# A change to a kernel

A Trainium2 kernel in Tile for eight cores. Each change is traced through the code before it is run; then its result is given, and at the end why.

## The inputs

From the reference program:

~~~python
kernel_name = 'mk_sandwich_d1_jaxref_r4_623ace'
~~~

The reference program's inputs, by name, type and shape, before any split over the cores:

~~~text
L0_attn_x: bfloat16 [2, 2048, 256]
L0_attn_ln1_g: bfloat16 [256]
L0_attn_ln1_b: bfloat16 [256]
L0_attn_ln2_g: bfloat16 [256]
L0_attn_ln2_b: bfloat16 [256]
L0_attn_time_decay: bfloat16 [256]
L0_attn_time_first: bfloat16 [256]
L0_attn_time_mix_k: bfloat16 [256]
L0_attn_time_mix_v: bfloat16 [256]
L0_attn_time_mix_r: bfloat16 [256]
L0_attn_att_Wk: bfloat16 [256, 256]
L0_attn_att_Wv: bfloat16 [256, 256]
L0_attn_att_Wr: bfloat16 [256, 256]
L0_attn_att_Wo: bfloat16 [256, 256]
L0_attn_cm_k: bfloat16 [256]
L0_attn_cm_r: bfloat16 [256]
L0_attn_ffn_Wk: bfloat16 [1024, 256]
L0_attn_ffn_Wr: bfloat16 [256, 256]
L0_attn_ffn_Wv: bfloat16 [256, 1024]
L0_ffn_ln1_g: bfloat16 [256]
L0_ffn_ln1_b: bfloat16 [256]
L0_ffn_ln2_g: bfloat16 [256]
L0_ffn_ln2_b: bfloat16 [256]
L0_ffn_Wq: bfloat16 [256, 256]
L0_ffn_Wk: bfloat16 [256, 256]
L0_ffn_Wv: bfloat16 [256, 256]
L0_ffn_Wo: bfloat16 [256, 256]
L0_ffn_Wg: bfloat16 [256, 8]
L0_ffn_W1: bfloat16 [8, 256, 1024]
L0_ffn_b1: bfloat16 [8, 1024]
L0_ffn_W2: bfloat16 [8, 1024, 256]
L0_ffn_b2: bfloat16 [8, 256]
~~~

## The kernel

This version passes the check below. Parts that the changes do not touch are left out, as marked.

~~~python
# ... lines 1 to 4 stand in the diff
HB = mybir.dt.bfloat16
FH = mybir.dt.float16
AF = mybir.ActivationFunctionType
ALU = mybir.AluOpType
AX = mybir.AxisListType
PSUM = bass.MemoryType.PSUM
EPS = 1e-5
GAMMA = 3.4
L_LO, L_HI = 1e-28, 1e30
NEG = -1e38
def input_shard_spec():
    return {}
def _tables():
    tab = np.zeros((8, 26), np.float32)
    for pid in range(8):
        b, r = divmod(pid, 4)
        for R in range(8):
            rb, rr = divmod(R, 4)
            ok = rb == b and rr < r
            tab[pid, R] = 512.0 * (r - 1 - rr) if ok else 0.0
            tab[pid, 8 + R] = 1.0 if ok else 0.0
            tab[pid, 16 + R] = 0.0 if ok else NEG
        tab[pid, 24] = 1.0 if r else 0.0
        tab[pid, 25] = 0.0 if r else NEG
    return tab
def kernel(tc, ins, outs):
    nc = tc.nc
    out = outs[0]
    A = lambda n: ins["L0_attn_" + n]
    B = lambda n: ins["L0_ffn_" + n]
# ... lines 35 to 53 stand in the diff
        ph = (pid * 512 + 4095) & 4095
        ph2 = (pid * 512 + 4094) & 4095
# ... lines 56 to 98 stand in the diff
        def bn(pool, src, n, P=128, tag=""):
            mv = pool.tile([P, n, 2], F, name="mv" + tag)
            for i in range(n):
                st = pool.tile([P, 6], F, name="st" + tag, bufs=4)
                V.bn_stats(st[:], src(i))
                V.bn_aggr(mv[:, i, :], st[:])
            return mv
        def rstd(pool, mv, n, scale, bias, P=128, tag=""):
            r = pool.tile([P, n], F, name="rs" + tag)
            S.activation(r[:], mv[:, :, 1], AF.Ln, scale=scale, bias=bcol(bias)[:P, :])
            S.activation(r[:], r[:], AF.Exp, scale=-0.5)
            return r
        bc = {}
        def bcol(v):
            if v not in bc:
                t = cp.tile([128, 1], F, name="bc%d" % len(bc))
                V.memset(t[:], v)
                bc[v] = t
            return bc[v]
        E1 = EPS * EPS
# ... lines 119 to 157 stand in the diff
                        n = min(4, nrow - r0)
                        t = pp.tile([128, 512], HB, name="tw", bufs=2, tag="tp")
# ... lines 160 to 209 stand in the diff
            V.memset(ppx[:, :, 0:1], NEG)
            V.tensor_scalar(ppx[:, :, 1:2], kS[:, :, 0:1], hmask, hneg, op0=ALU.mult, op1=ALU.add)
            V.tensor_scalar(aax[:, :, 1:2], vS[:, :, 0:1], hmask, None, op0=ALU.mult)
            for ot in range(2):
                V.tensor_copy(bbx[:, ot, 1:2], hmask)
            e1 = ap.tile([128, 2, 511], F, name="e1")
            e2 = ap.tile([128, 2, 511], F, name="e2")
            e2v = ap.tile([128, 2, 511], F, name="e2v")
# ... lines 218 to 228 stand in the diff
            sm = ap.tile([128, 3, 2], F, name="smr")
            V.tensor_copy(sm[:], st[:, :, :, 512])
            sall = ap.tile([128, 8, 3, 2], F, name="sall")
            with tc.collective(replica_groups=ALL, shared_outs=[sall[:]], sems=1) as cc:
# ... lines 233 to 247 stand in the diff
            V.tensor_copy(b1T[:], b1p[:])
# ... lines 249 to 296 stand in the diff
            for ot in range(2):
                T.matmul(psx[0:1, :256], lhsT=rw[:, ot, 0:1], rhs=woT[:, ot, :], start=ot == 0, stop=ot == 1)
            V.tensor_add(x1h[:], psx[0:1, :256], x0h[0:1, :])
            for i in range(4):
                ps = mm()
                for ot in range(2):
                    T.matmul(ps[:, :256], lhsT=rw[:, ot, 1 + i * 128:1 + (i + 1) * 128], rhs=woT[:, ot, :], start=ot == 0, stop=ot == 1)
                V.tensor_add(x1[:, i, :], ps[:, :256], x0[:, i, :])
            mv2h = bn(ap, lambda i: x1h[:, :], 1, P=1, tag="h")
            mv2 = bn(ap, lambda i: x1[:, i, :], 4, tag="a")
            t2h = rstd(ap, mv2h, 1, 1.0, EPS, P=1, tag="h2")
            t2 = rstd(ap, mv2, 4, 1.0, EPS, tag="a2")
            z2 = ap.tile([128, 4, 256], FH, name="zz")
            z2h = ap.tile([1, 256], FH, name="z2h")
            V.tensor_scalar(z2h[:], x1h[:], mv2h[:, 0, 0:1], t2h[:], op0=ALU.subtract, op1=ALU.mult)
            for i in range(4):
                V.tensor_scalar(z2[:, i, :], x1[:, i, :], mv2[:, i, 0:1], t2[:, i:i + 1], op0=ALU.subtract, op1=ALU.mult)
            xcT = ap.tile([128, 2, 513], FH, name="xcT")
            zt = tp()
            zth = pp.tile([128, 2, 2], FH, name="sm", bufs=1)
            for ct in range(2):
                T.transpose(zth[:, ct, 0:1], z2h[:, ct * 128:(ct + 1) * 128], identh[0:1, 0:1])
                for i in range(4):
                    T.transpose(zt[:, ct, i * 128:(i + 1) * 128], z2[:, i, ct * 128:(ct + 1) * 128], identh[:])
            for ct in range(2):
# ... lines 322 to 343 stand in the diff
                for ct in range(2):
                    T.matmul(ps[:, :256], lhsT=xr2[:, ct, i * 128:(i + 1) * 128], rhs=frT[:, ct, :], start=ct == 0, stop=ct == 1)
                V.tensor_scalar(sg[:, i, :], ps[:, :256], -40.0, None, op0=ALU.max)
                S.activation(sg[:, i, :], sg[:, i, :], AF.Exp, scale=-1.0)
                S.activation(sg[:, i, :], sg[:, i, :], AF.Ln, bias=bcol(1.0)[:, :])
                S.activation(sg[:, i, :], sg[:, i, :], AF.Exp, scale=-1.0)
            x2 = ap.tile([128, 4, 256], F, name="x2")
            for i in range(4):
                ps = mm()
                for h in range(8):
                    T.matmul(ps[:, :256], lhsT=kk[:, h, i * 128:(i + 1) * 128], rhs=fvT[:, h, :], start=h == 0, stop=h == 7)
                V.tensor_mul(x2[:, i, :], ps[:, :256], sg[:, i, :])
                V.tensor_add(x2[:, i, :], x2[:, i, :], x1[:, i, :])
            mv3 = bn(ap, lambda i: x2[:, i, :], 4, tag="a")
            t3 = rstd(ap, mv3, 4, 1.0, EPS, tag="a1")
            for i in range(4):
                V.tensor_scalar(y[:, i, :], x2[:, i, :], mv3[:, i, 0:1], t3[:, i:i + 1], op0=ALU.subtract, op1=ALU.mult)
                V.tensor_add(y[:, i, :], y[:, i, :], xo[:, i, :])
            mv4 = bn(ap, lambda i: y[:, i, :], 4, tag="a")
            t4 = rstd(ap, mv4, 4, 1 + EPS, E1, tag="a2")
            t5 = rstd(ap, mv4, 4, 1.0, EPS, tag="a1")
            z4 = ap.tile([128, 4, 256], FH, name="zz")
            for i in range(4):
                V.tensor_scalar(z4[:, i, :], y[:, i, :], mv4[:, i, 0:1], t4[:, i:i + 1], op0=ALU.subtract, op1=ALU.mult)
            for i in range(4):
                G.tensor_scalar(z0[:, i, :], y[:, i, :], mv4[:, i, 0:1], t5[:, i:i + 1], op0=ALU.subtract, op1=ALU.mult)
            wkg = ap.tile([128, 2, 256], FH, name="wkg")
            for ct in range(2):
                G.tensor_scalar(wkg[:, ct, :], wk[:, ct, :], par(11, ct), 0.0, op0=ALU.mult, op1=ALU.add)
            zt = tp()
            for ct in range(2):
                for i in range(4):
                    T.transpose(zt[:, ct, i * 128:(i + 1) * 128], z4[:, i, ct * 128:(ct + 1) * 128], identh[:])
            zT = ap.tile([128, 2, 512], FH, name="zT")
            hT = ap.tile([128, 2, 512], FH, name="hT")
            for ct in range(2):
                S.copy(zT[:, ct, :], zt[:, ct, :])
# ... lines 381 to 388 stand in the diff
                for ct in range(2):
                    T.matmul(ps[:], lhsT=wkg[:, ct, hl * 128:(hl + 1) * 128], rhs=zT[:, ct, :], start=ct == 0, stop=ct == 1)
                V.tensor_copy(ks[:, hl, :], ps[:])
                S.activation(sqk[:, hl, :], ps[:], AF.Square)
            for hl in range(2):
                ps = mm()
                for ct in range(2):
                    T.matmul(ps[:], lhsT=wq[:, ct, hl * 128:(hl + 1) * 128], rhs=hT[:, ct, :], start=ct == 0, stop=ct == 1)
                V.tensor_scalar(qs[:, hl, :], ps[:], 0.25, None, op0=ALU.mult)
                S.activation(sqq[:, hl, :], ps[:], AF.Square, scale=0.25)
            for i in range(4):
                ps = mm()
                for ct in range(2):
                    T.matmul(ps[:, :256], lhsT=hT[:, ct, i * 128:(i + 1) * 128], rhs=wv[:, ct, :], start=ct == 0, stop=ct == 1)
                src = ps[:, :256].rearrange("p (h s d) -> p s h d", h=2, s=8)
                V.tensor_copy(vs[:, :, i, :].rearrange("p s (h d) -> p s h d", h=2), src)
            nk = ap.tile([8, 2], F, name="nk")
            cs = ap.tile([8, 2, 512], F, name="cs")
            csh = ap.tile([8, 2, 512], FH, name="csh")
            for hl in range(2):
                ps = mm()
                T.matmul(ps[0:8, :], lhsT=ind8t[:], rhs=sqk[:, hl, :], start=True, stop=True)
                V.reduce_sum(nk[:, hl:hl + 1], ps[0:8, :], axis=AX.X)
                V.tensor_scalar(nk[:, hl:hl + 1], nk[:, hl:hl + 1], GAMMA * GAMMA / (512.0 * 16.0), None, op0=ALU.mult)
                ps = mm()
# ... lines 414 to 440 stand in the diff
        for e in range(8):
            G.dma_start(out=w1[:, e], in_=B("W1")[e, :, :].rearrange("(n p) f -> p n f", p=128))
            G.dma_start(out=w2[:, e], in_=B("W2")[e, :, :].rearrange("(n p) d -> p n d", p=128))
        Va = wp.tile([128, 8, 4, 2, 32], FH, name="Va")
        V.memset(Va[:], 1.0)
        V.tensor_copy(Va[:, :, :, :, 0:16], Vr[:].rearrange("p r i (h d) -> p r i h d", h=2))
        onesh = wp.tile([128, 1], FH, name="onesh")
        V.memset(onesh[:], 1.0)
        of = out[:, :, :].rearrange("b t c -> (b t) c")
        def attend(bp, good):
            pools = []
            def ms(dt=F):
                return pools[-1].tile([128, 512], dt, name="ms" if dt == F else "mh", bufs=2 if len(pools) == 1 else 8, tag="ms")
            def post(rd, acc):
# ... lines 455 to 459 left out
                with tc.collective(replica_groups=ALL, shared_outs=[cl[:]], sems=1) as cc:
                    for s_ in range(2):
                        for hl in range(2):
                            o = 32 * hl + 16 * s_
                            cc.remote_dma_broadcast_einops(cl[:, s_, hl, :], ac[o:o + 16], remote_sem=cc.sems[0],
                                                           rearrange="R d S t -> S (R d) t")
                    cc.wait_inc(cc.sems[0], 64, acquire=[cl[:]])
                yield 2
                if good is not None:
                    gd = bp.tile([128, 2, 128], F, name="gd", bufs=2)
                    V.tensor_scalar(gd[:], cl[:, 1], L_LO, None, op0=ALU.is_ge)
                    V.scalar_tensor_tensor(gd[:], cl[:, 1], L_HI, gd[:], op0=ALU.is_le, op1=ALU.mult, accum_out=good[:, rd:rd + 1])
# ... lines 472 to 479 left out
                for hl in range(2):
                    T.matmul(ps[:, :256], lhsT=cn[:, hl, :], rhs=wo[:, hl, :], start=hl == 0, stop=hl == 1)
                V.tensor_add(xb[:], ps[:, :256], z0[:, rd, :])
                mv = bn(bp, lambda i: xb[:], 1, tag="e")
                yield 1
                t6 = rstd(bp, mv, 1, 1.0, EPS, tag="e")
                z5 = bp.tile([128, 256], FH, name="z5", bufs=2)
                V.tensor_scalar(z5[:], xb[:], mv[:, 0, 0:1], t6[:], op0=ALU.subtract, op1=ALU.mult)
                yield 2
                zt = ms(FH)
# ... lines 490 to 504 left out
                V.tensor_scalar(wt[:], lgs[:], srt[:, 0:1], None, op0=ALU.subtract)
                yield 1
                S.activation(wt[:], wt[:], AF.Exp)
                V.scalar_tensor_tensor(wt[:], lgs[:], srt[:, 1:2], wt[:], op0=ALU.is_ge, op1=ALU.mult, accum_out=ws[:])
                V.reciprocal(ws[:], ws[:])
                V.tensor_scalar(wt[:], wt[:], ws[:], None, op0=ALU.mult)
# ... lines 511 to 514 left out
                T.transpose(wtT[0:8, 0:128], wth[:], identh[:])
                wts = bp.tile([8, 128], FH, name="wts", bufs=2)
                V.tensor_copy(wts[:], wtT[0:8, 0:128])
                if last and good is not None:
                    with tc.collective(replica_groups=ALL, shared_outs=[goods[:]], sems=1) as cc:
                        cc.remote_dma_broadcast_einops(goods[:].rearrange("p r s -> p r s"), good[:], remote_sem=cc.sems[0], repeat="R p f -> S p R f")
                        cc.wait_inc(cc.sems[0], 16, acquire=[goods[:]])
# ... lines 522 to 524 left out
                    T.matmul(gp[0:1, 0:32], lhsT=onesh[:], rhs=gh[:], start=True, stop=True)
                    gs = bp.tile([1, 1], F, name="gs")
                    V.reduce_sum(gs[:], gp[0:1, 0:32], axis=AX.X)
                    V.tensor_scalar(flag[:], gs[:], 8 * 128 * 1024.0, None, op0=ALU.not_equal)
                yp = ms()
                T.matmul(yp[:, :256], lhsT=wts[:], rhs=b2t[:], start=True, stop=True)
# ... lines 531 to 533 left out
                for f4 in range(16):
                    ps = ms()[:].rearrange("p (k t) -> p k t", k=4)
                    for k in range(4):
                        e, f = divmod(4 * f4 + k, 8)
                        for ct in range(2):
                            T.matmul(ps[:, k, :], lhsT=w1[:, e, ct, f * 128:(f + 1) * 128], rhs=xt[:, ct, :], start=ct == 0, stop=ct == 1)
                    V.tensor_add(hp[:, 4 * f4:4 * f4 + 4, :], ps, b1T[:, 4 * f4:4 * f4 + 4].unsqueeze(2).to_broadcast([128, 4, 128]))
                    if f4 % 4:
                        yield 1
                yield 1
                order = [0, 1, 2, 3, 4, 5, 6, 7] if last else [6, 7, 0, 1, 2, 3, 4, 5]
                step = 1 if last else 2
# ... lines 546 to 552 stand in the diff
                    for f in range(8):
                        T.matmul(yp[:, :256], lhsT=h1[:, 8 * e + f, :], rhs=w2[:, e, f, :], start=f == 0, stop=f == 7)
                    V.scalar_tensor_tensor(xb[:], yp[:, :256], wt[:, e:e + 1], xb[:], op0=ALU.mult, op1=ALU.add)
                mv = bn(bp, lambda i: xb[:], 1, tag="f")
                yield 4
                t7 = rstd(bp, mv, 1, 1.0, EPS, tag="f")
                ob = bp.tile([128, 256], HB, name="ob", bufs=2)
                V.tensor_scalar(xb[:], xb[:], mv[:, 0, 0:1], t7[:], op0=ALU.subtract, op1=ALU.mult)
                V.tensor_add(ob[:], xb[:], y[:, rd, :])
                oall = bp.tile([128, 8, 256], HB, name="oall", bufs=2)
                with tc.collective(replica_groups=ALL, shared_outs=[oall[:]], sems=1) as cc:
                    cc.remote_dma_broadcast_einops(oall[:], ob[:], remote_sem=cc.sems[0], repeat="R p f -> S p R f")
                    cc.wait_inc(cc.sems[0], 16, acquire=[oall[:]])
                o4 = of.rearrange("(r i p) c -> i p r c", r=8, p=128)
                for h in range(2):
                    SY.dma_start(out=o4[rd, :, 4 * h:4 * h + 4, :], in_=oall[:, 4 * h:4 * h + 4, :])
            units = [(rd, kt, b, hl) for rd in range(4) for kt in range(16) for b in range(2) for hl in range(2)]
# ... lines 570 to 574 left out
            def av(g, pt):
                for i, (rd, kt, b, hl) in enumerate(g):
                    if (kt, b, hl) == (0, 0, 0):
                        accs[rd] = pp.tile([128, 512], F, name="acc", bufs=1)
                    j = 32 * (2 * b + hl)
                    T.matmul(accs[rd][j:j + 32, :], lhsT=Va[:, 4 * b + kt // 4, kt % 4, hl, :], rhs=pt[:, i, :],
                             start=kt == 0, stop=kt == 15)
                    if (kt, b, hl) == (15, 1, 1):
                        t_ = post(rd, accs[rd])
                        bg.append([next(t_), t_])
            with tc.tile_pool(name="tps", bufs=1, space=PSUM) as pp, tc.manual_schedule(engines={mybir.EngineType.PE, mybir.EngineType.Activation}):
                pools.append(pp)
                for n, g in enumerate(groups):
                    nb = 2 if n % 2 else 3
                    sp = pp.tile([128, nb, 512], F, name="spB" if n % 2 else "spA", bufs=1)
                    for i, (rd, kt, b, hl) in enumerate(g):
                        j = 32 * (2 * b + hl)
                        T.matmul(sp[:, i, :], lhsT=Kt[j:j + 32, 4 * b + kt // 4, (kt % 4) * 128:(kt % 4 + 1) * 128],
                                 rhs=Qt[j:j + 32, 4 * b:4 * b + 4, rd * 128:(rd + 1) * 128], start=True, stop=True)
# ... lines 594 to 606 left out
            with tc.tile_pool(name="eps", bufs=1, space=PSUM) as pp:
# ... lines 608 to 614 left out
        with tc.tile_pool(name="tp", bufs=1) as bp:
            attend(bp, good)
        bad = nc.values_load(flag[0:1, 0:1], min_val=0, max_val=1)
        with tc.If(bad != 0):
            with tc.tile_pool(name="fb", bufs=1) as fb, tc.tile_pool(name="fbs", bufs=1, space=PSUM) as fp:
# ... lines 620 to 636 left out
            with tc.tile_pool(name="tp2", bufs=1) as bp:
                attend(bp, None)
~~~

## The check

Each version is built for the chip and then run in the instruction-level simulator with its race detector on. The run must end, and the outputs must be finite and agree with the reference within bounds. A version can fail by a data race, a semaphore race, a deadlock, NaN or inf, wrong values, a read of memory that it has not written, or a refusal by the build. The simulator fills memory that was never written with NaN and refuses most reads of bytes that still belong to an earlier tile. Tile gives a tile its slot at its first write; tiles of one tag take their slots in the order in which the code first writes them, while other ready work may be reordered; a deadlock over slots is found when the kernel is built. The race detector takes semaphore waits and drains, with what follows from them, as order. Queue order serves between TensorE's matmuls and transposes, except in the row-tile case below; on another engine it does not order a compute instruction's write after an earlier compute instruction's read, whatever the distance. It also counts as data races, when nothing orders them, two engines on one PSUM bank and 32-partition quadrant, reads included; two matmuls from different row tiles of one tiling mode into one bank and quadrant; and two Pool instructions in which different Q7 cores both read or both write the same 16 partitions, the cores being counted from each operand's start partition. A wait on an engine's compute instruction covers its earlier compute instructions. Most reads of SBUF or PSUM bytes last written under another tensor's name are refused, padding included.

## Change 1, to the kernel above

~~~diff
--- before.py
+++ after.py
@@ -1,4 +1,5 @@
 import contextlib
+import ml_dtypes
 import numpy as np
 from concourse import bass, mybir
 F = mybir.dt.float32
@@ -35,19 +36,28 @@
     ALL = [list(range(8))]
     V, S, G, T, SY = nc.vector, nc.scalar, nc.gpsimd, nc.tensor, nc.sync
     pid = SY.partition_id()
-    S.preload_act_table_set("natural_log_exp_and_others")
     c_tab = nc.inline_tensor(_tables(), name="c_tab")
     eye = np.eye(128, dtype=np.float32)
-    c_eyeh = nc.inline_tensor(eye.astype(np.float16), name="c_eyeh")
+    c_eyeb = nc.inline_tensor(eye.astype(ml_dtypes.bfloat16), name="c_eyeb")
     c_iota = nc.inline_tensor(np.arange(513, dtype=np.float32)[None], name="c_iota")
-    ind8 = np.zeros((128, 8), np.float32)
+    ind8 = np.zeros((128, 8), ml_dtypes.bfloat16)
     ind8[np.arange(128), np.arange(128) // 16] = 1.0
     c_ind8 = nc.inline_tensor(ind8, name="c_ind8")
-    c_perm = nc.inline_tensor(np.array([[0, 1], [1, 0]], np.float16), name="c_perm")
+    c_perm = nc.inline_tensor(np.array([[0, 1], [1, 0]], ml_dtypes.bfloat16), name="c_perm")
     with tc.tile_pool(name="cp", bufs=1) as cp, contextlib.ExitStack() as _stk:
         astk = contextlib.ExitStack()
         ap = astk.enter_context(tc.tile_pool(name="ap", bufs=1))
         xf = A("x")[:, :, :].rearrange("b t c -> (b t) c")
+        def wload(name, src, eng, rows, pool=cp):
+            t = pool.tile([128, rows // 128, src.shape[1]], HB, name=name)
+            eng.dma_start(out=t[:], in_=src[:, :].rearrange("(n p) c -> p n c", p=128))
+            return t
+        identb = cp.tile([128, 128], HB, name="identb")
+        S.dma_start(out=identb[:], in_=c_eyeb[:, :])
+        wk_r = wload("wk_r", A("att_Wk"), S, 256, ap)
+        wv_r = wload("wv_r", A("att_Wv"), S, 256, ap)
+        wr_r = wload("wr_r", A("att_Wr"), S, 256, ap)
+        S.preload_act_table_set("natural_log_exp_and_others")
         xo = cp.tile([128, 4, 256], HB, name="xo")
         xh = cp.tile([2, 256], HB, name="xh")
         SY.dma_start(out=xo[:], in_=xf[bass.ds(pid * 512, 512), :].rearrange("(n p) c -> p n c", p=128))
@@ -56,43 +66,36 @@
         SY.dma_start(out=xh[0:1, :], in_=xf[bass.ds(ph, 1), :])
         SY.dma_start(out=xh[1:2, :], in_=xf[bass.ds(ph2, 1), :])
         tab = cp.tile([128, 26], F, name="tab")
+        perm = cp.tile([2, 2], HB, name="perm")
+        SY.dma_start(out=perm[:], in_=c_perm[:, :])
         SY.dma_start(out=tab[:], in_=c_tab[bass.ds(pid, 1), :].to_broadcast([128, 26]))
-        identh = cp.tile([128, 128], FH, name="identh")
-        S.dma_start(out=identh[:], in_=c_eyeh[:, :])
-        identb = cp.tile([128, 128], HB, name="identb")
-        V.tensor_copy(identb[:], identh[:])
-        prow = cp.tile([15, 256], HB, name="prow")
+        prow = cp.tile([7, 256], HB, name="prow")
+        prow2 = cp.tile([8, 256], HB, name="prow2")
         names = [A("ln1_g"), A("ln1_b"), A("time_mix_k"), A("time_mix_v"), A("time_mix_r"), A("time_decay"),
                  A("time_first"), A("ln2_g"), A("ln2_b"), A("cm_k"), A("cm_r"), B("ln1_g"), B("ln1_b"),
                  B("ln2_g"), B("ln2_b")]
         for i, n in enumerate(names):
-            (S, G)[i % 2].dma_start(out=prow[i:i + 1, :], in_=n[:].unsqueeze(0))
-        perm = cp.tile([2, 2], FH, name="perm")
-        S.dma_start(out=perm[:], in_=c_perm[:, :])
-        def wload(name, src, eng, rows, pool=cp):
-            t = pool.tile([128, rows // 128, src.shape[1]], HB, name=name)
-            eng.dma_start(out=t[:], in_=src[:, :].rearrange("(n p) c -> p n c", p=128))
-            return t
-        wk_r = wload("wk_r", A("att_Wk"), S, 256, ap)
-        wv_r = wload("wv_r", A("att_Wv"), S, 256, ap)
-        wr_r = wload("wr_r", A("att_Wr"), S, 256, ap)
-        wo_r = wload("wo_r", A("att_Wo"), G, 256, ap)
-        fk_r = wload("fk_r", A("ffn_Wk"), G, 1024, ap)
-        fr_r = wload("fr_r", A("ffn_Wr"), G, 256, ap)
-        fv_r = wload("fv_r", A("ffn_Wv"), G, 256, ap)
+            if i < 7:
+                G.dma_start(out=prow[i:i + 1, :], in_=n[:].unsqueeze(0))
+            else:
+                SY.dma_start(out=prow2[i - 7:i - 6, :], in_=n[:].unsqueeze(0))
         iota = ap.tile([128, 513], F, name="iota")
-        S.dma_start(out=iota[:], in_=c_iota[:, :].to_broadcast([128, 513]))
-        ind8t = cp.tile([128, 8], F, name="ind8t")
-        S.dma_start(out=ind8t[:], in_=c_ind8[:, :])
-        wq = wload("wq", B("Wq"), G, 256)
-        wk = wload("wk", B("Wk"), G, 256)
-        wv = wload("wv", B("Wv"), G, 256)
-        wo = wload("wo", B("Wo"), G, 256)
-        wg = wload("wg", B("Wg"), G, 256)
+        SY.dma_start(out=iota[:], in_=c_iota[:, :].to_broadcast([128, 513]))
+        wo_r = wload("wo_r", A("att_Wo"), SY, 256, ap)
+        fk_r = wload("fk_r", A("ffn_Wk"), SY, 1024, ap)
+        fr_r = wload("fr_r", A("ffn_Wr"), SY, 256, ap)
+        fv_r = wload("fv_r", A("ffn_Wv"), SY, 256, ap)
+        ind8t = cp.tile([128, 8], HB, name="ind8t")
+        SY.dma_start(out=ind8t[:], in_=c_ind8[:, :])
+        wk = wload("wk", B("Wk"), SY, 256)
+        wq = wload("wq", B("Wq"), SY, 256)
+        wv = wload("wv", B("Wv"), SY, 256)
+        wo = wload("wo", B("Wo"), SY, 256)
+        wg = wload("wg", B("Wg"), SY, 256)
         b1r = cp.tile([64, 128], HB, name="b1r")
-        G.dma_start(out=b1r[:], in_=B("b1")[:, :].rearrange("e (n f) -> (e n) f", f=128))
+        SY.dma_start(out=b1r[:], in_=B("b1")[:, :].rearrange("e (n f) -> (e n) f", f=128))
         b2t = cp.tile([8, 256], HB, name="b2t")
-        G.dma_start(out=b2t[:], in_=B("b2")[:, :])
+        SY.dma_start(out=b2t[:], in_=B("b2")[:, :])
         y = cp.tile([128, 4, 256], F, name="y")
         z0 = cp.tile([128, 4, 256], F, name="z0")
         hmask, hneg = tab[:, 24:25], tab[:, 25:26]
@@ -119,39 +122,66 @@
         bcol(E1)
         bcol(EPS)
         bcol(1.0)
+        onesb = cp.tile([128, 128], HB, name="onesb")
+        V.memset(onesb[:], 1.0)
+        wz = ap.tile([128, 512], HB, name="wz")
+        V.memset(wz[:], 0.0)
         bcol(1e-12)
         with astk, tc.tile_pool(name="aps", bufs=1, space=PSUM) as pp:
             def tp():
                 return pp.tile([128, 2, 512], FH, name="tp", bufs=2)
             def mm():
-                return pp.tile([128, 512], F, name="mm", bufs=5)
+                return pp.tile([128, 512], F, name="mm", bufs=4)
+            identh = cp.tile([128, 128], FH, name="identh")
+            mv = bn(ap, lambda i: xo[:, i, :], 4, tag="a")
+            s2 = rstd(ap, mv, 4, 1 + EPS, E1, tag="a2")
             mvh = bn(ap, lambda i: xh[:, :], 1, P=2, tag="h")
-            mv = bn(ap, lambda i: xo[:, i, :], 4, tag="a")
             s2h = rstd(ap, mvh, 1, 1 + EPS, E1, P=2, tag="h2")
-            s2 = rstd(ap, mv, 4, 1 + EPS, E1, tag="a2")
+            s1 = rstd(ap, mv, 4, 1.0, EPS, tag="a1")
             s1h = rstd(ap, mvh, 1, 1.0, EPS, P=2, tag="h1")
-            s1 = rstd(ap, mv, 4, 1.0, EPS, tag="a1")
-            zz = ap.tile([128, 4, 256], FH, name="zz")
-            zh = ap.tile([2, 256], FH, name="zh")
-            for i in range(4):
-                V.tensor_scalar(zz[:, i, :], xo[:, i, :], mv[:, i, 0:1], s2[:, i:i + 1], op0=ALU.subtract, op1=ALU.mult)
-            V.tensor_scalar(zh[:], xh[:], mvh[:, 0, 0:1], s2h[:], op0=ALU.subtract, op1=ALU.mult)
-            x0 = ap.tile([128, 4, 256], F, name="x0")
-            x0h = ap.tile([2, 256], F, name="x0h")
-            for i in range(4):
-                G.tensor_scalar(x0[:, i, :], xo[:, i, :], mv[:, i, 0:1], s1[:, i:i + 1], op0=ALU.subtract, op1=ALU.mult)
-            G.tensor_scalar(x0h[:], xh[:], mvh[:, 0, 0:1], s1h[:], op0=ALU.subtract, op1=ALU.mult)
+            def parts(mvx, sx, n, P, tag):
+                nm = ap.tile([P, n], F, name="nm" + tag)
+                V.scalar_tensor_tensor(nm[:], mvx[:, :, 0], -1.0, sx[:], op0=ALU.mult, op1=ALU.mult)
+                res = []
+                for q, src in enumerate((sx, nm)):
+                    hb = ap.tile([P, n], HB, name="hb%d%s" % (q, tag))
+                    lo = ap.tile([P, n], F, name="lo%d%s" % (q, tag))
+                    V.tensor_copy(hb[:], src[:])
+                    V.tensor_sub(lo[:], src[:], hb[:])
+                    res += [src, lo]
+                return res
+            pk = parts(mv, s2, 4, 128, "a")
+            pkh = parts(mvh, s2h, 1, 2, "h")
+            dg = ap.tile([128, 4, 4, 128], HB, name="dg")
+            for i in range(4):
+                for q in range(4):
+                    V.tensor_scalar(dg[:, i, q, :], identb[:], pk[q][:, i:i + 1], None, op0=ALU.mult)
+            dgh = ap.tile([2, 4, 2], HB, name="dgh")
+            for q in range(4):
+                V.tensor_scalar(dgh[:, q, :], perm[:], pkh[q][:, 0:1], None, op0=ALU.mult)
+            zps = [mm(), mm()]
+            zph = pp.tile([128, 2, 2], F, name="sm", bufs=1)
+            for ct in range(2):
+                cs_ = slice(ct * 128, (ct + 1) * 128)
+                for i in range(4):
+                    for q in range(4):
+                        T.matmul(zps[ct][:, i * 128:(i + 1) * 128], lhsT=xo[:, i, cs_] if q < 2 else onesb[:], rhs=dg[:, i, q, :],
+                                 start=q == 0, stop=q == 3)
+                for q in range(4):
+                    T.matmul(zph[:, ct, :], lhsT=xh[:, cs_] if q < 2 else onesb[0:2, :], rhs=dgh[:, q, :], start=q == 0, stop=q == 3)
             ptp = pp.tile([128, 2, 16], HB, name="sm", bufs=1)
             for ct in range(2):
-                T.transpose(ptp[:, ct, 0:15], prow[:, ct * 128:(ct + 1) * 128], identb[:15, :15])
+                T.transpose(ptp[:, ct, 0:7], prow[:, ct * 128:(ct + 1) * 128], identb[:7, :7])
             pT = cp.tile([128, 2, 16], F, name="pT")
-            V.tensor_copy(pT[:, :, 0:15], ptp[:, :, 0:15])
-            par = lambda i, ct: pT[:, ct, i:i + 1]
-            om = cp.tile([128, 2, 3], F, name="om")
-            V.tensor_scalar(om[:], pT[:, :, 2:5], -1.0, 1.0, op0=ALU.mult, op1=ALU.add)
+            pT2 = cp.tile([128, 2, 8], F, name="pT2")
+            V.tensor_copy(pT[:, :, 0:7], ptp[:, :, 0:7])
+            par = lambda i, ct: pT[:, ct, i:i + 1] if i < 7 else pT2[:, ct, i - 7:i - 6]
             wdec = cp.tile([128, 2], F, name="wdec")
             S.activation(wdec[:], pT[:, :, 5], AF.Exp)
             V.tensor_scalar(wdec[:], wdec[:], -1.0, None, op0=ALU.mult)
+            C1, C2 = 25.0, 55.0
+            uc = cp.tile([128, 2], F, name="uc")
+            V.tensor_scalar(uc[:], pT[:, :, 6], C1, None, op0=ALU.add)
             def wT(dst_fn, src, nrow, ncol):
                 for ct in range(ncol):
                     for r0 in range(0, nrow, 4):
@@ -160,50 +190,52 @@
                         for r in range(n):
                             T.transpose(t[:, r * 128:(r + 1) * 128], src[:, r0 + r, ct * 128:(ct + 1) * 128], identb[:])
                         dst_fn(ct, r0 * 128, n * 128, t)
-            wcur = ap.tile([128, 3, 2, 256], FH, name="wcur")
-            wprv = ap.tile([128, 3, 2, 256], FH, name="wprv")
+            wT3 = ap.tile([128, 3, 2, 256], HB, name="wT3")
             for j, wr_ in enumerate((wk_r, wv_r, wr_r)):
-                def f(ct, o, n, t, j=j):
-                    S.activation(wcur[:, j, ct, :], t[:, :256], AF.Copy, scale=par(2 + j, ct))
-                    V.tensor_scalar(wprv[:, j, ct, :], t[:, :256], om[:, ct, j:j + 1], None, op0=ALU.mult)
-                wT(f, wr_, 2, 2)
-            xaT = ap.tile([128, 2, 514], FH, name="xaT")
-            zt = tp()
-            for ct in range(2):
-                for i in range(4):
-                    T.transpose(zt[:, ct, i * 128:(i + 1) * 128], zz[:, i, ct * 128:(ct + 1) * 128], identh[:])
-            zth = pp.tile([128, 2, 2], FH, name="sm", bufs=1)
-            for ct in range(2):
-                T.transpose(zth[:, ct, :], zh[:, ct * 128:(ct + 1) * 128], perm[:])
-            for ct in range(2):
-                V.tensor_scalar(xaT[:, ct, 0:2], zth[:, ct, :], par(0, ct), par(1, ct), op0=ALU.mult, op1=ALU.add)
+                wT(lambda ct, o, n, t, j=j: S.copy(wT3[:, j, ct, :], t[:, :256]), wr_, 2, 2)
+            xaT = ap.tile([128, 2, 514], F, name="xaT")
+            for ct in range(2):
+                V.tensor_scalar(xaT[:, ct, 0:2], zph[:, ct, :], par(0, ct), par(1, ct), op0=ALU.mult, op1=ALU.add)
             V.tensor_scalar(xaT[:, :, 0:2], xaT[:, :, 0:2], hmask, None, op0=ALU.mult)
-            for ct in range(2):
-                V.tensor_scalar(xaT[:, ct, 2:514], zt[:, ct, :], par(0, ct), par(1, ct), op0=ALU.mult, op1=ALU.add)
+            S.activation(xaT[:, 0, 2:514], zps[0][:], AF.Identity, scale=par(0, 0), bias=par(1, 0))
+            V.tensor_scalar(xaT[:, 1, 2:514], zps[1][:], par(0, 1), par(1, 1), op0=ALU.mult, op1=ALU.add)
+            df = ap.tile([128, 2, 513], F, name="df")
+            x32 = ap.tile([128, 2, 2, 513], F, name="x32")
+            xhi = ap.tile([128, 3, 2, 513], FH, name="xhi")
+            xlo = ap.tile([128, 2, 2, 513], FH, name="xlo")
+            for ct in range(2):
+                V.tensor_sub(df[:, ct], xaT[:, ct, 1:514], xaT[:, ct, 0:513])
+                V.scalar_tensor_tensor(x32[:, 0, ct], df[:, ct], par(2, ct), xaT[:, ct, 0:513], op0=ALU.mult, op1=ALU.add)
+                S.copy(xhi[:, 0, ct], x32[:, 0, ct])
+                V.tensor_sub(xlo[:, 0, ct], x32[:, 0, ct], xhi[:, 0, ct])
+            for ct in range(2):
+                V.scalar_tensor_tensor(xhi[:, 1, ct], df[:, ct], par(3, ct), xaT[:, ct, 0:513], op0=ALU.mult, op1=ALU.add)
+            for ct in range(2):
+                G.tensor_scalar(x32[:, 1, ct], df[:, ct], par(4, ct), 0.0, op0=ALU.mult, op1=ALU.add)
+                G.tensor_add(x32[:, 1, ct], x32[:, 1, ct], xaT[:, ct, 0:513])
+                S.copy(xhi[:, 2, ct], x32[:, 1, ct])
+                G.tensor_sub(xlo[:, 1, ct], x32[:, 1, ct], xhi[:, 2, ct])
             kS = ap.tile([128, 2, 513], F, name="kS")
             vS = ap.tile([128, 2, 513], F, name="vS")
             er = ap.tile([128, 2, 513], F, name="er")
             psh = pp.tile([128, 6], F, name="sm", bufs=1)
-            for j in range(3):
+            for j, dst in ((0, kS), (1, vS), (2, er)):
+                srcs = [(ct, t) for ct in range(2) for t in ([xhi[:, j, ct]] + ([xlo[:, j // 2, ct]] if j != 1 else []))]
                 for ot in range(2):
                     os_ = slice(ot * 128, (ot + 1) * 128)
                     ps = mm()
-                    for ct in range(2):
-                        T.matmul(ps[:], lhsT=wcur[:, j, ct, os_], rhs=xaT[:, ct, 2:514], start=ct == 0, stop=False)
-                        T.matmul(ps[:], lhsT=wprv[:, j, ct, os_], rhs=xaT[:, ct, 1:513], start=False, stop=ct == 1)
+                    for n, (ct, t) in enumerate(srcs):
+                        T.matmul(ps[:], lhsT=wT3[:, j, ct, os_], rhs=t[:, 1:513], start=n == 0, stop=n == len(srcs) - 1)
                     c = j * 2 + ot
-                    for ct in range(2):
-                        T.matmul(psh[:, c:c + 1], lhsT=wcur[:, j, ct, os_], rhs=xaT[:, ct, 1:2], start=ct == 0, stop=False)
-                        T.matmul(psh[:, c:c + 1], lhsT=wprv[:, j, ct, os_], rhs=xaT[:, ct, 0:1], start=False, stop=ct == 1)
-                    if j == 0:
-                        S.copy(kS[:, ot, 1:513], ps[:])
-                    elif j == 1:
-                        S.copy(vS[:, ot, 1:513], ps[:])
-                    else:
-                        V.tensor_scalar(er[:, ot, 1:513], ps[:], -40.0, None, op0=ALU.max)
-            V.tensor_copy(kS[:, :, 0], psh[:, 0:2])
-            V.tensor_copy(vS[:, :, 0], psh[:, 2:4])
-            V.tensor_scalar(er[:, :, 0], psh[:, 4:6], -40.0, None, op0=ALU.max)
+                    for n, (ct, t) in enumerate(srcs):
+                        T.matmul(psh[:, c:c + 1], lhsT=wT3[:, j, ct, os_], rhs=t[:, 0:1], start=n == 0, stop=n == len(srcs) - 1)
+                    S.copy(dst[:, ot, 1:513], ps[:])
+                V.tensor_copy(dst[:, :, 0], psh[:, 2 * j:2 * j + 2])
+            for ot in range(2):
+                G.tensor_scalar(er[:, ot], er[:, ot], 3e38, -40.0, op0=ALU.min, op1=ALU.max)
+            wps = pp.tile([128, 512], F, name="wps", bufs=1)
+            for _ in range(30):
+                T.matmul(wps[:], lhsT=wz[:, 0:128], rhs=wz[:], start=True, stop=True)
             st = ap.tile([128, 3, 2, 513], F, name="st")
             aax, bbx, ppx = st[:, 0], st[:, 1], st[:, 2]
             V.memset(st[:, 0:2, :, 0:1], 0.0)
@@ -218,11 +250,11 @@
             for ot in range(2):
                 V.tensor_tensor_scan(ppx[:, ot, 2:513], wdec[:, ot:ot + 1].to_broadcast([128, 511]), kS[:, ot, 1:512],
                                      ppx[:, ot, 1:2], op0=ALU.add, op1=ALU.max)
+                V.tensor_sub(e2[:, ot, :], kS[:, ot, 1:512], ppx[:, ot, 2:513])
+                S.activation(e2[:, ot, :], e2[:, ot, :], AF.Exp)
                 V.scalar_tensor_tensor(e1[:, ot, :], ppx[:, ot, 1:512], wdec[:, ot:ot + 1], ppx[:, ot, 2:513],
                                        op0=ALU.add, op1=ALU.subtract)
                 S.activation(e1[:, ot, :], e1[:, ot, :], AF.Exp)
-                V.tensor_sub(e2[:, ot, :], kS[:, ot, 1:512], ppx[:, ot, 2:513])
-                S.activation(e2[:, ot, :], e2[:, ot, :], AF.Exp)
                 G.tensor_mul(e2v[:, ot, :], e2[:, ot, :], vS[:, ot, 1:512])
                 V.tensor_tensor_scan(bbx[:, ot, 2:513], e1[:, ot, :], e2[:, ot, :], bbx[:, ot, 1:2], op0=ALU.mult, op1=ALU.add)
                 V.tensor_tensor_scan(aax[:, ot, 2:513], e1[:, ot, :], e2v[:, ot, :], aax[:, ot, 1:2], op0=ALU.mult, op1=ALU.add)
@@ -233,15 +265,52 @@
                 cc.remote_dma_broadcast_einops(sall[:].rearrange("p r s o -> p r (s o)"), sm[:].rearrange("p s o -> p (s o)"),
                                                remote_sem=cc.sems[0], repeat="R p f -> S p R f")
                 cc.wait_inc(cc.sems[0], 16, acquire=[sall[:]])
-            ku = ap.tile([128, 2, 513], F, name="ku")
-            for ot in range(2):
-                V.tensor_scalar(ku[:, ot, :], kS[:, ot, :], par(6, ot), None, op0=ALU.add)
             m1 = ap.tile([128, 2, 513], F, name="m1")
-            V.tensor_max(m1[:], ku[:], ppx[:])
+            E2 = ap.tile([128, 2, 513], F, name="E2")
+            qd, n1, d1, E = df, x32[:, 0], x32[:, 1], E2
+            for ot in range(2):
+                V.scalar_tensor_tensor(m1[:, ot], ppx[:, ot], uc[:, ot:ot + 1], kS[:, ot], op0=ALU.subtract, op1=ALU.max)
+                V.scalar_tensor_tensor(E2[:, ot], ppx[:, ot], par(6, ot), m1[:, ot], op0=ALU.subtract, op1=ALU.subtract)
+                S.activation(E2[:, ot], E2[:, ot], AF.Exp)
             S.activation(er[:], er[:], AF.Exp, scale=-1.0)
+            S.activation(er[:], er[:], AF.Ln, bias=bcol(1.0)[:, :])
+            for ot in range(2):
+                V.tensor_mul(n1[:, ot], aax[:, ot], E2[:, ot])
+                G.tensor_add(n1[:, ot], n1[:, ot], vS[:, ot])
+                V.tensor_mul(d1[:, ot], bbx[:, ot], E2[:, ot])
+                V.scalar_tensor_tensor(qd[:, ot], iota[:], wdec[:, ot:ot + 1], m1[:, ot], op0=ALU.mult, op1=ALU.subtract)
             cw = ap.tile([128, 2, 8], F, name="cw")
             for ot in range(2):
                 V.scalar_tensor_tensor(cw[:, ot, :], tab[:, 0:8], wdec[:, ot:ot + 1], tab[:, 16:24], op0=ALU.mult, op1=ALU.add)
+            pall = ap.tile([128, 2, 8], F, name="pall")
+            V.tensor_add(pall[:], cw[:], sall[:, :, 2, :].rearrange("p r o -> p o r"))
+            pm = ap.tile([128, 2], F, name="pm")
+            V.reduce_max(pm[:], pall[:], axis=AX.X)
+            V.tensor_sub(pall[:], pall[:], pm[:].unsqueeze(2).to_broadcast([128, 2, 8]))
+            V.tensor_sub(pm[:], pm[:], pT[:, :, 6])
+            S.activation(pall[:], pall[:], AF.Exp)
+            for ot in range(2):
+                V.tensor_scalar(E[:, ot], qd[:, ot], pm[:, ot:ot + 1], C2, op0=ALU.add, op1=ALU.min)
+                S.activation(E[:, ot], E[:, ot], AF.Exp)
+            ab = ap.tile([128, 2, 2], F, name="ab")
+            V.tensor_mul(pall[:], pall[:], tab[:, 8:16].unsqueeze(1).to_broadcast([128, 2, 8]))
+            for s_ in range(2):
+                abx = ap.tile([128, 2, 8], F, name="abx", bufs=2)
+                V.tensor_mul(abx[:], pall[:], sall[:, :, s_, :].rearrange("p r o -> p o r"))
+                V.reduce_sum(ab[:, s_, :], abx[:], axis=AX.X)
+            rw = ap.tile([128, 2, 513], FH, name="rw")
+            for ot in range(2):
+                V.scalar_tensor_tensor(d1[:, ot], E[:, ot], ab[:, 1, ot:ot + 1], d1[:, ot], op0=ALU.mult, op1=ALU.add)
+                S.activation(d1[:, ot], d1[:, ot], AF.Ln, bias=bcol(1.0)[:, :])
+                V.scalar_tensor_tensor(n1[:, ot], E[:, ot], ab[:, 0, ot:ot + 1], n1[:, ot], op0=ALU.mult, op1=ALU.add)
+                V.tensor_add(d1[:, ot], d1[:, ot], er[:, ot])
+                S.activation(d1[:, ot], d1[:, ot], AF.Exp, scale=-1.0)
+                V.tensor_mul(rw[:, ot], n1[:, ot], d1[:, ot])
+            ptp2 = pp.tile([128, 2, 8], HB, name="sm", bufs=1)
+            for ct in range(2):
+                T.transpose(ptp2[:, ct, :], prow2[:, ct * 128:(ct + 1) * 128], identb[:8, :8])
+            V.tensor_copy(pT2[:], ptp2[:])
+            V.tensor_copy(identh[:], identb[:])
             b1p = pp.tile([128, 64], HB, name="tw", bufs=2, tag="tp")
             T.transpose(b1p[:], b1r[:], identb[:64, :64])
             b1T = cp.tile([128, 64], F, name="b1T")
@@ -249,48 +318,24 @@
             woT = ap.tile([128, 2, 256], HB, name="woT")
             wT(lambda ct, o, n, t: S.copy(woT[:, ct, o:o + n], t[:, :n]), wo_r, 2, 2)
             fkT = ap.tile([128, 2, 1024], HB, name="fkT")
-            wT(lambda ct, o, n, t: S.copy(fkT[:, ct, o:o + n], t[:, :n]), fk_r, 8, 2)
+            wT(lambda ct, o, n, t: S.mul(fkT[:, ct, o:o + n], t[:, :n], 0.0625), fk_r, 8, 2)
             frT = ap.tile([128, 2, 256], HB, name="frT")
             wT(lambda ct, o, n, t: S.copy(frT[:, ct, o:o + n], t[:, :n]), fr_r, 2, 2)
             fvT = ap.tile([128, 8, 256], HB, name="fvT")
-            wT(lambda ct, o, n, t: S.copy(fvT[:, ct, o:o + n], t[:, :n]), fv_r, 2, 8)
-            pall = ap.tile([128, 2, 8], F, name="pall")
-            V.tensor_add(pall[:], cw[:], sall[:, :, 2, :].rearrange("p r o -> p o r"))
-            pm = ap.tile([128, 2], F, name="pm")
-            V.reduce_max(pm[:], pall[:], axis=AX.X)
-            V.tensor_sub(pall[:], pall[:], pm[:].unsqueeze(2).to_broadcast([128, 2, 8]))
-            S.activation(pall[:], pall[:], AF.Exp)
-            ab = ap.tile([128, 2, 2], F, name="ab")
-            V.tensor_mul(pall[:], pall[:], tab[:, 8:16].unsqueeze(1).to_broadcast([128, 2, 8]))
-            for s_ in range(2):
-                abx = ap.tile([128, 2, 8], F, name="abx", bufs=2)
-                V.tensor_mul(abx[:], pall[:], sall[:, :, s_, :].rearrange("p r o -> p o r"))
-                V.reduce_sum(ab[:, s_, :], abx[:], axis=AX.X)
-            D = ap.tile([128, 2, 513], F, name="D")
-            for ot in range(2):
-                V.tensor_scalar(D[:, ot, :], iota[:], wdec[:, ot:ot + 1], pm[:, ot:ot + 1], op0=ALU.mult, op1=ALU.add)
-            rw = ap.tile([128, 2, 513], FH, name="rw")
-            X = ap.tile([128, 3, 2, 513], F, name="X")
-            num = ap.tile([128, 2, 513], F, name="num")
-            den = ap.tile([128, 2, 513], F, name="den")
-            for ot in range(2):
-                V.tensor_max(m1[:, ot], m1[:, ot], D[:, ot])
-                V.tensor_sub(X[:, 0, ot], ppx[:, ot], m1[:, ot])
-                V.tensor_sub(X[:, 1, ot], D[:, ot], m1[:, ot])
-                G.tensor_sub(X[:, 2, ot], ku[:, ot], m1[:, ot])
-                for s_ in range(3):
-                    S.activation(X[:, s_, ot], X[:, s_, ot], AF.Exp)
-                V.tensor_mul(den[:, ot], bbx[:, ot], X[:, 0, ot])
-                V.scalar_tensor_tensor(den[:, ot], X[:, 1, ot], ab[:, 1, ot:ot + 1], den[:, ot], op0=ALU.mult, op1=ALU.add)
-                V.tensor_add(den[:, ot], den[:, ot], X[:, 2, ot])
-                V.scalar_tensor_tensor(den[:, ot], er[:, ot], 1.0, den[:, ot], op0=ALU.add, op1=ALU.mult)
-                S.activation(den[:, ot], den[:, ot], AF.Ln)
-                S.activation(den[:, ot], den[:, ot], AF.Exp, scale=-1.0)
-                G.tensor_mul(X[:, 2, ot], X[:, 2, ot], vS[:, ot])
-                V.tensor_mul(num[:, ot], aax[:, ot], X[:, 0, ot])
-                V.scalar_tensor_tensor(num[:, ot], X[:, 1, ot], ab[:, 0, ot:ot + 1], num[:, ot], op0=ALU.mult, op1=ALU.add)
-                V.tensor_add(num[:, ot], num[:, ot], X[:, 2, ot])
-                V.tensor_mul(rw[:, ot], num[:, ot], den[:, ot])
+            wT(lambda ct, o, n, t: S.mul(fvT[:, ct, o:o + n], t[:, :n], 256.0), fv_r, 2, 8)
+            x0 = ap.tile([128, 4, 256], F, name="x0")
+            x0h = ap.tile([2, 256], F, name="x0h")
+            nm1 = ap.tile([128, 4], F, name="nm1")
+            nm1h = ap.tile([2, 1], F, name="nm1h")
+            V.scalar_tensor_tensor(nm1[:], mv[:, :, 0], -1.0, s1[:], op0=ALU.mult, op1=ALU.mult)
+            V.scalar_tensor_tensor(nm1h[:], mvh[:, :, 0], -1.0, s1h[:], op0=ALU.mult, op1=ALU.mult)
+            for i in range(4):
+                G.tensor_scalar(x0[:, i, :], xo[:, i, :], s1[:, i:i + 1], nm1[:, i:i + 1], op0=ALU.mult, op1=ALU.add)
+            G.tensor_scalar(x0h[:], xh[:], s1h[:], nm1h[:], op0=ALU.mult, op1=ALU.add)
+            Kt = cp.tile([128, 8, 512], FH, name="Kt")
+            Qt = cp.tile([128, 8, 512], FH, name="Qt")
+            tc.keep_in_program_order(G.memset(Kt[:], -1.0))
+            tc.keep_in_program_order(G.memset(Qt[:], 0.0))
             x1 = ap.tile([128, 4, 256], F, name="x1")
             x1h = ap.tile([1, 256], F, name="x1h")
             psx = mm()
@@ -322,22 +367,25 @@
                 V.tensor_scalar(xcT[:, ct, 0:1], zth[:, ct, 0:1], par(7, ct), par(8, ct), op0=ALU.mult, op1=ALU.add)
                 V.tensor_scalar(xcT[:, ct, 1:513], zt[:, ct, :], par(7, ct), par(8, ct), op0=ALU.mult, op1=ALU.add)
             V.tensor_scalar(xcT[:, :, 0:1], xcT[:, :, 0:1], hmask, None, op0=ALU.mult)
-            df = ap.tile([128, 2, 512], FH, name="df")
+            df2 = ap.tile([128, 2, 512], FH, name="df2")
             xk2 = ap.tile([128, 2, 512], FH, name="xk2")
             xr2 = ap.tile([128, 2, 512], FH, name="xr2")
             for ct in range(2):
-                V.tensor_sub(df[:, ct], xcT[:, ct, 1:513], xcT[:, ct, 0:512])
-                V.scalar_tensor_tensor(xk2[:, ct], df[:, ct], par(9, ct), xcT[:, ct, 0:512], op0=ALU.mult, op1=ALU.add)
-            for ct in range(2):
-                V.scalar_tensor_tensor(xr2[:, ct], df[:, ct], par(10, ct), xcT[:, ct, 0:512], op0=ALU.mult, op1=ALU.add)
-            kk = ap.tile([128, 8, 512], HB, name="kk")
+                V.tensor_sub(df2[:, ct], xcT[:, ct, 1:513], xcT[:, ct, 0:512])
+                V.scalar_tensor_tensor(xk2[:, ct], df2[:, ct], par(9, ct), xcT[:, ct, 0:512], op0=ALU.mult, op1=ALU.add)
+            for ct in range(2):
+                V.scalar_tensor_tensor(xr2[:, ct], df2[:, ct], par(10, ct), xcT[:, ct, 0:512], op0=ALU.mult, op1=ALU.add)
+            kk = ap.tile([128, 8, 512], FH, name="kk")
             for h in range(8):
                 ps = mm()
                 for ct in range(2):
                     T.matmul(ps[:], lhsT=fkT[:, ct, h * 128:(h + 1) * 128], rhs=xk2[:, ct, :], start=ct == 0, stop=ct == 1)
-                rl = ap.tile([128, 512], FH, name="rl", bufs=3)
+                rl = ap.tile([128, 512], F, name="rl", bufs=3)
                 S.activation(rl[:], ps[:], AF.Relu)
-                V.tensor_mul(kk[:, h, :], rl[:], rl[:])
+                if h % 2:
+                    S.activation(kk[:, h, :], rl[:], AF.Square)
+                else:
+                    V.tensor_mul(kk[:, h, :], rl[:], ps[:])
             sg = ap.tile([128, 4, 256], F, name="sg")
             for i in range(4):
                 ps = mm()
@@ -381,8 +429,8 @@
                 V.tensor_scalar(hT[:, ct, :], zt[:, ct, :], par(11, ct), par(12, ct), op0=ALU.mult, op1=ALU.add)
             ks = ap.tile([128, 2, 512], FH, name="ks")
             qs = ap.tile([128, 2, 512], FH, name="qs")
-            sqk = ap.tile([128, 2, 512], F, name="sqk")
-            sqq = ap.tile([128, 2, 512], F, name="sqq")
+            sqk = ap.tile([128, 2, 512], HB, name="sqk")
+            sqq = ap.tile([128, 2, 512], HB, name="sqq")
             vs = ap.tile([128, 8, 4, 32], FH, name="vs")
             for hl in range(2):
                 ps = mm()
@@ -414,27 +462,21 @@
                 T.matmul(ps[0:8, :], lhsT=ind8t[:], rhs=sqq[:, hl, :], start=True, stop=True)
                 S.activation(cs[:, hl, :], ps[0:8, :], AF.Ln, scale=nk[:, hl:hl + 1], bias=bcol(1e-12)[0:8, :])
                 S.activation(csh[:, hl, :], cs[:, hl, :], AF.Exp, scale=0.5)
-            Kt = cp.tile([128, 8, 512], FH, name="Kt")
-            Qt = cp.tile([128, 8, 512], FH, name="Qt")
             Vr = cp.tile([128, 8, 4, 32], FH, name="Vr")
-            G.memset(Kt[:], -1.0)
-            G.memset(Qt[:], 0.0)
             with tc.collective(replica_groups=ALL, shared_outs=[Kt[:], Qt[:], Vr[:]], sems=3) as cc:
-                for hl in range(2):
-                    cc.remote_dma_broadcast_einops(Kt[32 * hl:32 * hl + 16], ks[:, hl, :], remote_sem=cc.sems[0],
-                                                   rearrange="R (S d) t -> S d R t", sizes=dict(d=16))
-                for hl in range(2):
-                    cc.remote_dma_broadcast_einops(Qt[32 * hl:32 * hl + 16], qs[:, hl, :], remote_sem=cc.sems[1],
-                                                   rearrange="R (S d) t -> S d R t", sizes=dict(d=16))
+                def send(dst, row, n, src, sem):
+                    for hl in range(2):
+                        for base in (0, 64):
+                            o = base + 32 * hl + row
+                            cc.remote_dma_broadcast_einops(dst[o:o + n], src[:, hl, :], remote_sem=cc.sems[sem],
+                                                           rearrange="R (S d) t -> S d R t", sizes=dict(d=n))
+                send(Kt, 0, 16, ks, 0)
+                send(Qt, 0, 16, qs, 1)
+                send(Qt, 16, 1, csh, 1)
                 cc.remote_dma_broadcast_einops(Vr[:], vs[:], remote_sem=cc.sems[2], rearrange="R p S i c -> S p R i c")
-                for hl in range(2):
-                    cc.remote_dma_broadcast_einops(Qt[32 * hl + 16:32 * hl + 17], csh[:, hl, :], remote_sem=cc.sems[1],
-                                                   rearrange="R (S d) t -> S d R t", sizes=dict(d=1))
-                cc.wait_inc(cc.sems[0], 32, acquire=[Kt[:]])
-                cc.wait_inc(cc.sems[1], 64, acquire=[Qt[:]])
+                cc.wait_inc(cc.sems[0], 64, acquire=[Kt[:]])
+                cc.wait_inc(cc.sems[1], 128, acquire=[Qt[:]])
                 cc.wait_inc(cc.sems[2], 16, acquire=[Vr[:]])
-            SY.dma_start(out=Kt[64:128, 4:8, :], in_=Kt[0:64, 4:8, :])
-            S.dma_start(out=Qt[64:128, 4:8, :], in_=Qt[0:64, 4:8, :])
         wp = _stk.enter_context(tc.tile_pool(name="wp", bufs=1))
         w1 = wp.tile([128, 8, 2, 1024], HB, name="w1")
         w2 = wp.tile([128, 8, 8, 256], HB, name="w2")
@@ -546,7 +588,7 @@
                 for o in range(0, 8, step):
                     o = 8 * order[o]
                     S.activation(h1[:, o:o + 8 * step, :], hp[:, o:o + 8 * step, :], AF.Gelu_apprx_tanh)
-                S.preload_act_table_set("natural_log_exp_and_others")
+                tc.keep_in_program_order(S.preload_act_table_set("natural_log_exp_and_others"))
                 yield 1
                 for e in order:
                     yp = ms()
~~~

### Trace

1. The diff, hunk by hunk.
 - Imports: `ml_dtypes`.
 - Constants and loads: `c_eyeb`, `c_perm` and `c_ind8` become bf16. `prow` splits into `prow` (7 rows) and `prow2` (8 rows). Loads move between the S, G and SY queues.
 - Front: `onesb`, `wz`; `mm` goes from 5 to 4 buffers; `parts`, `dg`, `dgh`. Matmuls into `zps` and `zph` (name "sm") replace the transposes. `ptp` (name "sm") carries 7 columns, and `pT2` is new.
 - Projections: `wT3`, fp32 `xaT`, `df`, `x32`, `xhi`, `xlo`; `psh` (name "sm"); `wps` and 30 matmuls.
 - Scan: the `e2` lines move before `e1`.
 - After the collective: the new `m1`, `E2`, `n1`, `d1` algebra; `ptp2` (name "sm"); `identh` copied from `identb`.
 - Weights and residual: `S.mul` scales, `x0` through `nm1`, `Kt`/`Qt` memsets moved up.
 - Channel mix: `df2`, `kk` in fp16, Square on alternate `h`.
 - `sqk`/`sqq` become bf16.
 - Collective: `send` with four destinations per hl and base pair; waits 64, 128, 16. Two DMAs removed.
 - The table preload is kept in program order.

2. PSUM space in pool "aps". A "tp" tile is 2·512·2 bytes = 2 KiB, one bank, with 2 buffers; `tw` joins it through `tag="tp"`. "mm" is 512·4 = 2 KiB, 4 banks. "sm" has 1 buffer, one bank. "wps" has one bank. 2+4+1+1 = 8, the whole of the memory. The old count was 2+5+1 = 8, and it fits only if all the tiles named "sm" share one slot. Separate slots for `ptp`, `zth` and `psh` would have made 10 banks. So the name is the tag, and "sm" is a single slot. The space closes, with the fact that one "sm" tile can live at a time.

3. The order of the "sm" tiles in the new code. `zph` is first written by `T.matmul(zph[:, ct, :], lhsT=xh[:, cs_] if q < 2 else onesb[0:2, :], ...)`, ct 0 then 1, q 0 to 3. Next comes `ptp`, first written by `T.transpose(ptp[:, ct, 0:7], prow[...], identb[:7, :7])`. Then come `psh`, `ptp2` and the later `zth`. Does each tile finish its reads before the next needs the slot?

4. The readers of `zph`. The only one is `V.tensor_scalar(xaT[:, ct, 0:2], zph[:, ct, :], par(0, ct), par(1, ct), op0=ALU.mult, op1=ALU.add)`, for ct 0 and 1. It stands after the `ptp` block in the code. The slot of `zph` is released only after both of these reads.

5. What that reader needs. `par = lambda i, ct: pT[:, ct, i:i + 1] if i < 7 else pT2[...]`, so par(0, ct) and par(1, ct) are `pT[:, ct, 0:1]` and `pT[:, ct, 1:2]`. Their writer is `V.tensor_copy(pT[:, :, 0:7], ptp[:, :, 0:7])`, the only write of `pT`. That copy needs the `ptp` transposes. Those need the "sm" slot, which `zph` holds until the reads of step 4.

6. Can another order escape? First writes within one tag follow code order, so `zph` takes the slot before `ptp`. Reordering other ready work does not help, since the read of `zph` is not ready without `pT`. No other copy of `zph` to SBUF is printed in the hunk, which is shown whole between these lines. The chain is: `ptp` transpose waits for release of `zph`, which waits for the `xaT` read, which waits for `pT`, which waits for the `ptp` transpose. In the old code `ptp` came first, was copied to `pT`, and only then was `zth` written, so the slot turned over. The cycle is closed on every schedule.

7. Other "sm" turns. `psh` is written after `zph`'s reads in code and read by the `dst[:, :, 0]` copies with j = 0, 1, 2 before `ptp2`. `ptp2` is copied to `pT2` before the later `zth`, and par(7..14) is used only after that. These turns would move.

8. The four "mm" slots: `zps` takes two, read by the `S.activation` and `V.tensor_scalar` for columns 2:514, also by way of `pT`. The projections take the other slots one at a time and are copied at once. No second cycle arises there.

9. Operand legality of the new lines. `V.tensor_mul(kk[:, h, :], rl[:], ps[:])` has a single PSUM input, as the Trainium skill on PSUM requires for VectorE. `G.tensor_scalar(er...)`, `G.tensor_add(n1...)` and the Pool work on `x32` touch SBUF only. `zph` matmuls contract over 2 partitions on both operands, and `dgh` is [2, 4, 2]; the shapes agree. `T.transpose(ptp2...)` is bf16 into a bf16 tile with 8 columns, an even count. The `ptp` transpose writes 7 of 16 columns, an odd count; its stray half-word falls at column 7, which the 0:7 copy does not read.

10. Semaphores in `send`. `Kt`: 2 hl × 2 bases = 4 broadcasts, 16 each, 64, matching `wait_inc(cc.sems[0], 64`. `Qt`: 4 for `qs` and 4 for `csh`, 8·16 = 128, matching. `Vr`: 16. Rows for base 64, hl 1, row 16: 112, inside 128. The old scale was 2 broadcasts for 32, so the count agrees. The removed DMAs duplicated rows 0:64 to 64:128, and the new bases write them directly.

11. New reads against writers. `onesb` and `wz` are memset. `identh` is written by `V.tensor_copy(identh[:], identb[:])` before the `z2` transposes. `E` aliases `E2`, with `n1` using it before the overwrite in code, under one tensor name. SBUF in `ap`: the new tiles (`dg` 4096 bytes, the fp32 `df` 4104, `x32` 8208, `xhi` 6156 and others) stand against removed `X` 12312, `num`, `den`, `ku`, `D` 4104 each and `wcur`/`wprv`. The total is not formed here.

12. Weighing. The value changes, the collective counts and the operands give no fault. The one-slot cycle of steps 3 to 6 is met before any instruction runs, and no schedule avoids it. The forecast is a slot deadlock found when the kernel is built, with `ptp` waiting on `zph`.

Verdict before the run: it deadlocks (chance of passing: 3 in 100).

### Result

The version deadlocked.

~~~text
concourse.bass_interp.DeadlockException: Deadlock detected!
Tile sm_295 (needed by I-296, InstMatmult from kernel.py::174) is waiting for a slot of tag 'sm' (without tag= or offset=, a tile's tag is its name) of pool 'aps' (bufs=1); all of that tag's slots are held by sm_254.
If the tiles on a line above must be live at the same time, raise bufs= for their tag or give some of them another tag.
Core 0, ins I-297, InstMatmult from kernel.py::174 deadlocked waiting for instruction I-296, InstMatmult from kernel.py::174 to start in instruction I-297
Core 0, ins I-300, InstTensorCopy from kernel.py::177 deadlocked waiting for instruction I-296, InstMatmult from kernel.py::174 to complete in instruction I-300
Core 0, ins I-300, InstTensorCopy from kernel.py::177 deadlocked waiting for instruction I-297, InstMatmult from kernel.py::174 to complete in instruction I-300
Core 0, ins I-302, InstActivation from kernel.py::180 deadlocked waiting for instruction I-300, InstTensorCopy from kernel.py::177 to complete in instruction I-302
Core 0, ins I-303, InstTensorScalarPtr from kernel.py::181 deadlocked waiting for instruction I-302, InstActivation from kernel.py::180 to complete in instruction I-303
Core 0, ins I-305, InstTensorScalarPtr from kernel.py::184 deadlocked waiting for instruction I-300, InstTensorCopy from kernel.py::177 to complete in instruction I-305
Core 0, ins I-332, InstTensorScalarPtr from kernel.py::198 deadlocked waiting for instruction I-300, InstTensorCopy from kernel.py::177 to complete in instruction I-332
Core 0, ins I-333, InstTensorScalarPtr from kernel.py::198 deadlocked waiting for instruction I-300, InstTensorCopy from kernel.py::177 to complete in instruction I-333
Core 0, ins I-333, InstTensorScalarPtr from kernel.py::198 deadlocked waiting for instruction I-332, InstTensorScalarPtr from kernel.py::198 to start in instruction I-333
Core 0, ins I-334, InstTensorScalarPtr from kernel.py::199 dea
~~~

## Trying a fix

Steps 3 to 6 already found this: `sm_295`, wanted by `I-296`, is `ptp`, and the holder `sm_254` is `zph`. `I-300` is the blocked `pT` copy. The message's tail is cut. Writing and draining `ptp` before `zph` cures it within eight banks.

~~~diff
--- before.py
+++ after.py
@@ -160,4 +160,10 @@
             for q in range(4):
                 V.tensor_scalar(dgh[:, q, :], perm[:], pkh[q][:, 0:1], None, op0=ALU.mult)
+            ptp = pp.tile([128, 2, 16], HB, name="sm", bufs=1)
+            for ct in range(2):
+                T.transpose(ptp[:, ct, 0:7], prow[:, ct * 128:(ct + 1) * 128], identb[:7, :7])
+            pT = cp.tile([128, 2, 16], F, name="pT")
+            pT2 = cp.tile([128, 2, 8], F, name="pT2")
+            V.tensor_copy(pT[:, :, 0:7], ptp[:, :, 0:7])
             zps = [mm(), mm()]
             zph = pp.tile([128, 2, 2], F, name="sm", bufs=1)
@@ -170,10 +176,4 @@
                 for q in range(4):
                     T.matmul(zph[:, ct, :], lhsT=xh[:, cs_] if q < 2 else onesb[0:2, :], rhs=dgh[:, q, :], start=q == 0, stop=q == 3)
-            ptp = pp.tile([128, 2, 16], HB, name="sm", bufs=1)
-            for ct in range(2):
-                T.transpose(ptp[:, ct, 0:7], prow[:, ct * 128:(ct + 1) * 128], identb[:7, :7])
-            pT = cp.tile([128, 2, 16], F, name="pT")
-            pT2 = cp.tile([128, 2, 8], F, name="pT2")
-            V.tensor_copy(pT[:, :, 0:7], ptp[:, :, 0:7])
             par = lambda i, ct: pT[:, ct, i:i + 1] if i < 7 else pT2[:, ct, i - 7:i - 6]
             wdec = cp.tile([128, 2], F, name="wdec")
~~~

`ptp` now takes the "sm" slot first and needs only `prow` and `identb`. Its copy to `pT` frees the slot for `zph`, whose readers then find `pT` ready; `psh`, `ptp2` and `zth` follow in turn. No tile, bank or semaphore count changes. The remaining risk is a fault that the deadlock hid, in the new scan algebra or the four-way sends, neither of which has run yet. Chance of passing: 82 in 100.

The patched version stopped with an error in the simulator.

~~~text
concourse.bass_interp.WorkerFailure: Worker process crashed during simulation: 2 (exit code 1), 3 (exit code 1), 4 (exit code 1), 6 (exit code 1), 8 (exit code 1)
Worker 2 raised AssertionError: Valid range for Ln on the Scalar Engine is [-1.8446744073709552e19, 1.8446744073709552e19], got 7.694699e23
(The other workers' errors are in this exception's `raised`, and on stderr.)
~~~

### A second try, on top of the first

The slot deadlock is gone and a fault it hid now shows. Worker 2 refuses a Ln input of 7.694699e23, beyond 1.8446744073709552e19. That is about exp(55): `E` is clamped at `C2`, which the change set to 55.0, then multiplied by `ab[:, 1]` into `d1`, which goes to `AF.Ln`. The bound's logarithm is 44.36. The sum in `ab` reaches at most 3 earlier shards times 512, 1536, whose logarithm is 7.34, so `C2` must stay below 37. The 36.0 chosen gives at most 6.7e18. `C1` drops to 20.0 so that a clamped `E` still exceeds the largest `E2` by exp(16); a `vS` weight held at 1 errs by about exp(-20). The other new Ln, on `er`, sees at most about exp(40), 2.4e17, within range.

~~~diff
--- before.py
+++ after.py
@@ -180,5 +180,5 @@
             S.activation(wdec[:], pT[:, :, 5], AF.Exp)
             V.tensor_scalar(wdec[:], wdec[:], -1.0, None, op0=ALU.mult)
-            C1, C2 = 25.0, 55.0
+            C1, C2 = 20.0, 36.0
             uc = cp.tile([128, 2], F, name="uc")
             V.tensor_scalar(uc[:], pT[:, :, 6], C1, None, op0=ALU.add)
~~~

The Ln input is now bounded by 1536·exp(36) plus 512·exp(20), under the limit whatever the inputs. The smallest `d1` after Exp is near exp(-83), about 9e-37, still a normal fp32 number. The two clamps add relative errors near 1e-7 times the ratio of the sums, small against fp16 `rw`. Later stages, the four-way sends among them, may not have been reached, and a third fault there is the chief risk. Chance of passing: 77 in 100.

The patched version passed the check.

The pass confirms both patches together: the slots turn over and no Ln input leaves its range. They cure both faults for the check; the patched version was not run on a chip. No run tested `C1` at 20.0 alone, and the Ln bound rests on `C2`, so 25.0 might have stayed. `zph` now waits for `ptp` to be copied out, and its readers need that copy in any case. The lower clamps give up some numerical margin.

## Why change 1 failed

The rule is the checker's stated one, that tiles of one tag are first written in code order, joined to `bufs=1`: a tile of a one-slot tag must have all its readers able to run before the next tile of that tag is written. Before the change the order was `ptp`, `pT`, then `zth`, so the scalars of `par` were ready when the slot's next tile needed them.

The second rule comes from the simulator's message: a Ln input must stay within 1.8446744073709552e19 in size. A clamp ahead of an Exp whose result is later summed and passed unscaled to Ln must therefore leave room for the factors that multiply it. Before the change, `m1` was the maximum over `ku`, `ppx` and `D`, so every Exp argument in `X` was at most 0 and the weighted sum in `den` was at most about 2049. Only the factor `er + 1` could then raise it by a large exponential, up to about exp(40) by the clamp at -40.

On a chip. The build stops while the instructions are being ordered, so no program exists and nothing reaches a chip.

The trace in hindsight. Steps 3 to 6 decided the deadlock and hold. The message confirms the shared tag inferred in step 2.

Step 12 is false where it says that the value changes give no fault: the new `d1` sent a value near exp(55) to Ln. The message of the first patched run names no line, but its value matches the exponent limit of 55.0, and the run with `C2` lowered passed. No step bounded the inputs of the new activations.

Step 1 is false in "four destinations per hl and base pair": `send` makes one broadcast for each pair of `hl` and `base`, four in all per call, as step 10 counts. Step 10 leaves out that the removed DMAs copied only the blocks 4:8 of rows 0:64, while the new broadcasts write all eight blocks of both bases.

Step 11 left the `ap` total unformed; the pass shows only that the space sufficed for the patched version.

To carry over. When the first write of a tile of a one-slot tag is moved ahead of that of another tile of the tag, check whether any reader of the first tile needs, even through a scalar helper such as `par`, data that comes out of the second. When a shared maximum gives way to fixed clamps, bound the input of every later Ln as well.
